# A change to a kernel

A Trainium2 kernel in Tile. Each change is traced through the code before it is run; then its result is given, and at the end why.

## The inputs

From the reference program:

~~~python
kernel_name = 'mk_hybrid_d1_jaxref_r8_3c020f'
~~~

The reference program's inputs, by name, type and shape:

~~~text
L0_attn_a_hidden_states: float32 [4, 512, 128]
L0_attn_a_rms1_w: float32 [128]
L0_attn_a_rms2_w: float32 [128]
L0_attn_a_in_proj_w: float32 [128, 512]
L0_attn_a_conv_w: float32 [256, 1, 4]
L0_attn_a_conv_b: float32 [256]
L0_attn_a_x_proj_w: float32 [256, 96]
L0_attn_a_dt_proj_w: float32 [64, 256]
L0_attn_a_dt_proj_b: float32 [256]
L0_attn_a_A_log: float32 [256, 16]
L0_attn_a_D_skip: float32 [256]
L0_attn_a_out_proj_w: float32 [256, 128]
L0_attn_a_router_w: float32 [128, 8]
L0_attn_a_Wg: float32 [8, 128, 512]
L0_attn_a_Wu: float32 [8, 128, 512]
L0_attn_a_Wd: float32 [8, 512, 128]
L0_attn_b_W_dq: float32 [64, 128]
L0_attn_b_W_uq: float32 [128, 64]
L0_attn_b_W_dkv: float32 [64, 128]
L0_attn_b_W_uk: float32 [128, 64]
L0_attn_b_W_uv: float32 [128, 64]
L0_attn_b_W_o: float32 [128, 128]
L0_ffn_w_gate: int32 [384, 128]
L0_ffn_w_up: int32 [384, 128]
L0_ffn_w_down: int32 [128, 384]
~~~

## The kernel

This version passes the check below.

~~~python
from contextlib import ExitStack
import concourse.bass as bass
import concourse.tile as tile
from concourse import mybir
from concourse.masks import make_identity
from concourse._compat import with_exitstack
F32 = mybir.dt.float32
I32 = mybir.dt.int32
BF16 = mybir.dt.bfloat16
AF = mybir.ActivationFunctionType
ALU = mybir.AluOpType
AX = mybir.AxisListType
PSUM = bass.MemoryType.PSUM
P = 128
B, L, C = 4, 512, 128
NT = L // P
EI, NS, KW, DTR = 256, 16, 4, 64
NE = EI // P
NEXP, FF = 8, 512
NFC = FF // P
HID = 384
NHC = HID // P
NH, HS, KVL = 16, 8, 64
NG = 4
EPS = 1e-5
BIG = 3.0e38
@with_exitstack
def block_kernel(ctx, tc, x, rms1_w, rms2_w, in_proj_w, conv_w, conv_b, x_proj_w,
                 dt_proj_w, dt_proj_b, A_log, D_skip, out_proj_w, router_w, Wg, Wu, Wd,
                 W_dq, W_dqT, W_uqT, W_dkvT, W_uk, W_uv, W_oT, w_gateT, w_upT, w_downT, out):
    nc = tc.nc
    const = ctx.enter_context(tc.tile_pool(name="const", bufs=1))
    keep = ctx.enter_context(tc.tile_pool(name="keep", bufs=B))
    small = ctx.enter_context(tc.tile_pool(name="small", bufs=4))
    experts = ExitStack()
    wpool = experts.enter_context(tc.tile_pool(name="experts", bufs=1))
    xs = []
    for b in range(B):
        xt = keep.tile([P, NT, C], F32, tag="x", name=f"x{b}")
        nc.sync.dma_start(xt, x[b].rearrange("(t p) c -> p t c", p=P))
        xs.append(xt)
    def load(name, shape, src, eng=None, dt=F32, pool=const):
        t = pool.tile(shape, dt, tag=name, name=name)
        (eng or nc.sync).dma_start(t, src)
        return t
    def column(v, n):
        return v.rearrange("(c p o) -> p c o", p=P, o=1)
    r1w = load("r1w", [P, 1, 1], column(rms1_w, 1), nc.scalar)
    w_in = load("w_in", [P, 2 * EI], in_proj_w, nc.scalar)
    cw = load("cw", [P, NE, KW], conv_w.rearrange("(c p) o k -> p c (o k)", p=P), nc.scalar)
    cb = load("cb", [P, NE, 1], column(conv_b, NE), nc.scalar)
    w_xp = load("w_xp", [P, NE, DTR + 2 * NS], x_proj_w.rearrange("(c p) m -> p c m", p=P), nc.scalar)
    w_dt = load("w_dt", [DTR, EI], dt_proj_w, nc.scalar)
    dtb = load("dtb", [P, NE, 1], column(dt_proj_b, NE), nc.scalar)
    A = load("A", [P, NE, NS], A_log.rearrange("(c p) n -> p c n", p=P), nc.scalar)
    Dk = load("Dk", [P, NE, 1], column(D_skip, NE), nc.scalar)
    w_op = load("w_op", [P, NE, C], out_proj_w.rearrange("(c p) m -> p c m", p=P))
    r2w = load("r2w", [P, 1, 1], column(rms2_w, 1))
    w_rt = load("w_rt", [P, NEXP], router_w)
    wg_m = load("wg_m", [P, NEXP, FF], Wg.rearrange("e p f -> p e f"), pool=wpool)
    wu_m = load("wu_m", [P, NEXP, FF], Wu.rearrange("e p f -> p e f"), pool=wpool)
    wd_m = load("wd_m", [P, NEXP, NFC, C], Wd.rearrange("e (c p) m -> p e c m", p=P), pool=wpool)
    ig = load("ig", [P, HID], w_gateT, dt=I32)
    iu = load("iu", [P, HID], w_upT, dt=I32)
    idn = load("idn", [P, NHC, C], w_downT.rearrange("(c p) m -> p c m", p=P), dt=I32)
    w_qk = const.tile([P, 2 * KVL], F32, tag="w_qk", name="w_qk")
    nc.sync.dma_start(w_qk[:, 0:KVL], W_dqT)
    nc.sync.dma_start(w_qk[:, KVL : 2 * KVL], W_dkvT)
    w_dq = load("w_dq", [KVL, C], W_dq)
    w_uq = load("w_uq", [KVL, C], W_uqT)
    w_uk = load("w_uk", [P, KVL], W_uk)
    w_uv = load("w_uv", [P, KVL], W_uv)
    w_o = load("w_o", [P, C], W_oT)
    ident = const.tile([P, P], F32, tag="ident", name="ident")
    make_identity(nc, ident)
    cmask = const.tile([P, P], F32, tag="cmask", name="cmask")
    nc.gpsimd.memset(cmask, 0.0)
    nc.gpsimd.affine_select(
        out=cmask, in_=cmask, pattern=[[-1, P]],
        compare_op=ALU.is_ge, fill=-BIG, base=0, channel_multiplier=1,
    )
    cmaskT = const.tile([P, P], F32, tag="cmaskT", name="cmaskT")
    nc.gpsimd.memset(cmaskT, 0.0)
    nc.gpsimd.affine_select(
        out=cmaskT, in_=cmaskT, pattern=[[1, P]],
        compare_op=ALU.is_ge, fill=-BIG, base=0, channel_multiplier=-1,
    )
    rank_i = const.tile([P, NEXP], I32, tag="rank_i", name="rank_i")
    nc.gpsimd.iota(rank_i, pattern=[[-1, NEXP]], base=NEXP, channel_multiplier=0)
    rank = const.tile([P, NEXP], F32, tag="rank", name="rank")
    nc.vector.tensor_copy(rank, rank_i)
    fwg = const.tile([P, HID], F32, tag="fwg", name="fwg")
    fwu = const.tile([P, HID], F32, tag="fwu", name="fwu")
    fwd = const.tile([P, NHC, C], F32, tag="fwd", name="fwd")
    def rsqrt(v, n):
        r = small.tile([P, n], F32, tag=f"rs{n}", name="rs_r")
        t = small.tile([P, n], F32, tag=f"rt{n}", name="rs_t")
        nc.vector.tensor_scalar(
            t.bitcast(I32), v.bitcast(I32), 1, None, ALU.logical_shift_right
        )
        nc.vector.tensor_scalar(
            r.bitcast(I32), t.bitcast(I32), -1.0, float(0x5F3759DF), ALU.mult, ALU.add
        )
        for _ in range(4):
            nc.vector.tensor_tensor(t, r, r, ALU.mult)
            nc.vector.scalar_tensor_tensor(t, t, -0.5, v, ALU.mult, ALU.mult)
            nc.vector.scalar_tensor_tensor(r, t, 1.5, r, ALU.add, ALU.mult)
        return r
    def moments(src):
        mv = small.tile([P, NT, 2], F32, tag="mv", name="mv")
        st = small.tile([P, NT, 6], F32, tag="st", name="st")
        for t in range(NT):
            nc.vector.bn_stats(st[:, t, :], src[:, t, :])
        for t in range(NT):
            nc.vector.bn_aggr(mv[:, t, :], st[:, t, :])
        return mv
    def layernorm(dst, src):
        mv = moments(src)
        v = small.tile([P, NT], F32, tag="v", name="ln_v")
        nc.vector.tensor_scalar(v, mv[:, :, 1], EPS, None, ALU.add)
        r = rsqrt(v, NT)
        for t in range(NT):
            nc.vector.tensor_scalar(
                dst[:, t, :], src[:, t, :], mv[:, t, 0:1], r[:, t : t + 1], ALU.subtract, ALU.mult
            )
    def rmsnorm(dst, src):
        mv = moments(src)
        v = small.tile([P, NT], F32, tag="v", name="rms_v")
        nc.vector.tensor_tensor(v, mv[:, :, 0], mv[:, :, 0], ALU.mult)
        nc.vector.scalar_tensor_tensor(v, v, EPS, mv[:, :, 1], ALU.add, ALU.add)
        r = rsqrt(v, NT)
        for t in range(NT):
            nc.vector.tensor_scalar(dst[:, t, :], src[:, t, :], r[:, t : t + 1], None, ALU.mult)
    def transposed(ps, dst, src, scale=None):
        pt = ps.tile([P, L], F32, tag="mm", name="pt")
        for t in range(NT):
            nc.tensor.transpose(pt[:, t * P : (t + 1) * P], src[:, t, :], ident)
        if scale is None:
            nc.scalar.copy(dst, pt)
        else:
            nc.scalar.activation(dst, pt, AF.Copy, scale=scale)
    hsT = [keep.tile([P, L], F32, tag="hsT", name=f"hsT{b}") for b in range(B)]
    base = [keep.tile([P, NT, C], F32, tag="base", name=f"base{b}") for b in range(B)]
    gates = [keep.tile([P, NT, NEXP], F32, tag="gates", name=f"gates{b}") for b in range(B)]
    nc.scalar.activation(A, A, AF.Exp)
    nc.vector.tensor_scalar(A, A, -1.0, None, ALU.mult)
    with ExitStack() as first:
        w1 = first.enter_context(tc.tile_pool(name="s1", bufs=1))
        w2 = first.enter_context(tc.tile_pool(name="s2", bufs=2))
        w3 = first.enter_context(tc.tile_pool(name="s3", bufs=3))
        ps_b = first.enter_context(tc.tile_pool(name="ps_b", bufs=2, space=PSUM))
        ps_y = first.enter_context(tc.tile_pool(name="ps_y", bufs=1, space=PSUM))
        ps = first.enter_context(tc.tile_pool(name="ps_m", bufs=2, space=PSUM))
        h0, xi, sz, dbc, delta, du = {}, {}, {}, {}, {}, {}
        def front(b):
            h0[b] = h = w2.tile([P, NT, C], F32, tag="h0", name=f"h0_{b}")
            layernorm(h, xs[b])
            hn = w1.tile([P, NT, C], F32, tag="hn", name="hn")
            rmsnorm(hn, h)
            hT = w1.tile([P, L], F32, tag="hT", name="hT")
            transposed(ps, hT, hn, r1w[:, 0, :])
            xp = w1.tile([P, NE, L + KW - 1], F32, tag="xp", name="xp")
            nc.gpsimd.memset(xp[:, :, 0 : KW - 1], 0.0)
            sz[b] = w2.tile([P, NE, L], F32, tag="sz", name=f"sz_{b}")
            for m in range(2 * NE):
                pm = ps.tile([P, L], F32, tag="mm", name="pm")
                nc.tensor.matmul(pm, w_in[:, m * P : (m + 1) * P], hT, start=True, stop=True)
                nc.scalar.copy(xp[:, m, KW - 1 :] if m < NE else sz[b][:, m - NE, :], pm)
            yield
            xi[b] = w2.tile([P, NE, L], F32, tag="xi", name=f"xi_{b}")
            for e in range(NE):
                xc = xi[b][:, e, :]
                nc.vector.tensor_scalar(xc, xp[:, e, 0:L], cw[:, e, 0:1], None, ALU.mult)
                for k in range(1, KW):
                    nc.vector.scalar_tensor_tensor(
                        xc, xp[:, e, k : k + L], cw[:, e, k : k + 1], xc, ALU.mult, ALU.add
                    )
            yield
            for e in range(NE):
                xc = xi[b][:, e, :]
                nc.scalar.activation(xc, xc, AF.Silu, bias=cb[:, e, :])
            nc.scalar.activation(sz[b], sz[b], AF.Silu)
            pm = ps.tile([P, L], F32, tag="mm", name="pdbc")
            for e in range(NE):
                nc.tensor.matmul(
                    pm[: DTR + 2 * NS, :], w_xp[:, e, :], xi[b][:, e, :],
                    start=(e == 0), stop=(e == NE - 1),
                )
            dbc[b] = w2.tile([DTR + 2 * NS, L], F32, tag="dbc", name=f"dbc_{b}")
            nc.scalar.copy(dbc[b], pm[: DTR + 2 * NS, :])
            yield
            y = w1.tile([P, NE, L], F32, tag="sp_y", name="sp_y")
            r = w1.tile([P, NE, L], F32, tag="sp_r", name="sp_r")
            d = w1.tile([P, NE, L], F32, tag="sp_d", name="sp_d")
            delta[b] = dl = w2.tile([P, NE, L], F32, tag="delta", name=f"delta_{b}")
            for e in range(NE):
                pd = ps.tile([P, L], F32, tag="mm", name="pd")
                nc.tensor.matmul(
                    pd, w_dt[:, e * P : (e + 1) * P], dbc[b][0:DTR, :], start=True, stop=True
                )
                nc.scalar.activation(y[:, e, :], pd, AF.Abs, bias=dtb[:, e, :])
                nc.scalar.activation(r[:, e, :], pd, AF.Relu, bias=dtb[:, e, :])
            nc.scalar.activation(y, y, AF.Exp, scale=-1.0)
            nc.scalar.activation(dl, y, AF.Ln, bias=1.0)
            nc.vector.tensor_scalar(d, y, 1.0, -1.0, ALU.add, ALU.add)
            nc.gpsimd.tensor_tensor(d, y, d, ALU.subtract)
            nc.vector.tensor_tensor(dl, dl, d, ALU.add)
            nc.vector.tensor_tensor(dl, dl, r, ALU.add)
            du[b] = w2.tile([P, NE, L], F32, tag="du", name=f"du_{b}")
            nc.gpsimd.tensor_tensor(du[b], dl, xi[b], ALU.mult)
        def scan(b, ahead):
            yp = ps_y.tile([P, NE, L], F32, tag="yp", name="yp")
            def accumulate(n, hc):
                for e in range(NE):
                    nc.tensor.matmul(
                        yp[:, e, :], ident, hc[:, e, :], start=(n == 0), stop=(n == NS - 1)
                    )
            late = []
            for n in range(NS):
                pb = ps_b.tile([P, L], F32, tag="pb", name="pb")
                pc = ps_b.tile([P, L], F32, tag="pc", name="pc")
                for i, pp in ((n, pb), (NS + n, pc)):
                    nc.tensor.matmul(
                        pp,
                        ident[DTR : DTR + 2 * NS, DTR + i : DTR + i + 1].to_broadcast([2 * NS, P]),
                        dbc[b][DTR : DTR + 2 * NS, :], start=True, stop=True,
                    )
                da = w3.tile([P, NE, L], F32, tag="da", name="da")
                for e in range(NE):
                    nc.scalar.activation(da[:, e, :], delta[b][:, e, :], AF.Exp, scale=A[:, e, n : n + 1])
                cs = w3.tile([P, L], F32, tag="cs", name="cs", bufs=2)
                nc.scalar.copy(cs, pc)
                bx = w3.tile([P, NE, L], F32, tag="bx", name="bx", bufs=2)
                nc.vector.tensor_tensor(
                    bx, du[b], pb.unsqueeze(1).to_broadcast([P, NE, L]), ALU.mult
                )
                hst = w3.tile([P, NE, L], F32, tag="hst", name="hst", bufs=2)
                for e in range(NE):
                    nc.vector.tensor_tensor_scan(
                        hst[:, e, :], da[:, e, :], bx[:, e, :], 0.0, ALU.mult, ALU.add
                    )
                hc = w3.tile([P, NE, L], F32, tag="hc", name="hc")
                nc.gpsimd.tensor_tensor(
                    hc, hst, cs.unsqueeze(1).to_broadcast([P, NE, L]), ALU.mult
                )
                if n % 3 == 1:
                    next(ahead, None)
                late.append((n, hc))
                if len(late) > 1:
                    accumulate(*late.pop(0))
            accumulate(*late.pop(0))
            return yp
        def close(b, yp):
            y = w1.tile([P, NE, L], F32, tag="sp_y", name="y")
            for e in range(NE):
                nc.vector.scalar_tensor_tensor(
                    y[:, e, :], xi[b][:, e, :], Dk[:, e, :], yp[:, e, :], ALU.mult, ALU.add
                )
            nc.gpsimd.tensor_tensor(y, y, sz[b], ALU.mult)
            po = ps.tile([P, NT, C], F32, tag="mm", name="po")
            for t in range(NT):
                for e in range(NE):
                    nc.tensor.matmul(
                        po[:, t, :], y[:, e, t * P : (t + 1) * P], w_op[:, e, :],
                        start=(e == 0), stop=(e == NE - 1),
                    )
            h2 = w2.tile([P, NT, C], F32, tag="h2", name="h2")
            nc.vector.tensor_tensor(h2, h0[b], po, ALU.add)
            nc.gpsimd.tensor_tensor(base[b], xs[b], h2, ALU.add)
            hs = w1.tile([P, NT, C], F32, tag="hs", name="hs")
            rmsnorm(hs, h2)
            transposed(ps, hsT[b], hs, r2w[:, 0, :])
            route(b)
        def route(b):
            pl = ps.tile([P, NT, NEXP], F32, tag="mm", name="pl")
            for t in range(NT):
                nc.tensor.matmul(
                    pl[:, t, :], hsT[b][:, t * P : (t + 1) * P], w_rt, start=True, stop=True
                )
            def tmp(name, n=NEXP):
                return small.tile([P, NT, n], F32, tag=name, name=name)
            def wide(a):
                return a.to_broadcast([P, NT, NEXP])
            lg = tmp("lg")
            nc.vector.tensor_copy(lg, pl)
            best = tmp("best", 1)
            ez = tmp("ez")
            key = tmp("key")
            first = tmp("first", 1)
            sel = tmp("sel")
            hot = tmp("hot")
            ranks = rank.unsqueeze(1).to_broadcast([P, NT, NEXP])
            nc.vector.tensor_reduce(best[:, :, 0], lg, AX.X, ALU.max)
            nc.vector.tensor_tensor(ez, lg, wide(best), ALU.subtract)
            nc.scalar.activation(ez, ez, AF.Exp)
            for k, hit in enumerate((sel, hot)):
                if k:
                    nc.vector.tensor_reduce(best[:, :, 0], lg, AX.X, ALU.max)
                nc.vector.tensor_tensor(key, lg, wide(best), ALU.is_equal)
                nc.vector.tensor_tensor(key, key, ranks, ALU.mult)
                nc.vector.tensor_reduce(first[:, :, 0], key, AX.X, ALU.max)
                nc.vector.tensor_tensor(hit, key, wide(first), ALU.is_equal)
                if not k:
                    nc.vector.scalar_tensor_tensor(lg, hit, -BIG, lg, ALU.mult, ALU.add)
            nc.vector.tensor_tensor(sel, sel, hot, ALU.add)
            tot = tmp("tot", 1)
            nc.vector.tensor_reduce(tot[:, :, 0], ez, AX.X, ALU.add)
            nc.vector.reciprocal(tot, tot)
            nc.vector.tensor_tensor(ez, ez, sel, ALU.mult)
            nc.vector.tensor_tensor(gates[b], ez, wide(tot), ALU.mult)
        for _ in front(0):
            pass
        for b in range(B):
            close(b, scan(b, front(b + 1) if b + 1 < B else iter(())))
    for to, of in ((fwg, ig), (fwu, iu), (fwd, idn)):
        nc.vector.tensor_scalar(to, of, 1.0 / 127.0, None, ALU.mult)
    def ffn(work, ps_g, ps_d, src, dst):
        xn = work.tile([P, NT, C], F32, tag="xn", name="xn")
        layernorm(xn, src)
        xT = work.tile([P, L], F32, tag="xT", name="xT")
        transposed(ps_d, xT, xn)
        yield
        hT = work.tile([P, NHC, L], F32, tag="fh", name="fh")
        for f in range(NHC):
            glu(work, ps_g, hT[:, f, :], fwg[:, f * P : (f + 1) * P], fwu[:, f * P : (f + 1) * P], xT)
        yield
        pd = ps_d.tile([P, L], F32, tag="mm", name="fpd")
        for f in range(NHC):
            nc.tensor.matmul(pd, fwd[:, f, :], hT[:, f, :], start=(f == 0), stop=(f == NHC - 1))
        yT = work.tile([P, L], F32, tag="yT", name="yT")
        nc.scalar.copy(yT, pd)
        yield
        pt = ps_d.tile([P, NT, C], F32, tag="mm", name="fpt")
        for t in range(NT):
            nc.tensor.transpose(pt[:, t, :], yT[:, t * P : (t + 1) * P], ident)
        nc.vector.tensor_tensor(dst, src, pt, ALU.add)
    def glu(work, ps_g, dst, wg, wu, xT):
        pg = ps_g.tile([P, L], F32, tag="pg", name="pg")
        pu = ps_g.tile([P, L], F32, tag="pu", name="pu")
        nc.tensor.matmul(pg, wg, xT, start=True, stop=True)
        nc.tensor.matmul(pu, wu, xT, start=True, stop=True)
        sg = work.tile([P, L], F32, tag="sg", name="sg", bufs=3)
        nc.scalar.activation(sg, pg, AF.Silu)
        nc.vector.tensor_tensor(dst, sg, pu, ALU.mult)
    with ExitStack() as third:
        w2 = third.enter_context(tc.tile_pool(name="m2", bufs=2))
        ps_g = third.enter_context(tc.tile_pool(name="ps_g", bufs=2, space=PSUM))
        ps_d = third.enter_context(tc.tile_pool(name="ps_d", bufs=2, space=PSUM))
        def down(b, e, hT):
            pd = ps_d.tile([P, NT, C], F32, tag="mm", name="mpd")
            for t in range(NT):
                for f in range(NFC):
                    nc.tensor.matmul(
                        pd[:, t, :], hT[:, f, t * P : (t + 1) * P], wd_m[:, e, f, :],
                        start=(f == 0), stop=(f == NFC - 1),
                    )
            ye = w2.tile([P, NT, C], F32, tag="ye", name="ye")
            nc.vector.tensor_tensor(
                ye, gates[b][:, :, e : e + 1].to_broadcast([P, NT, C]), pd, ALU.mult
            )
            nc.gpsimd.tensor_tensor(base[b], base[b], ye, ALU.add)
        late = []
        feed = None
        for b in range(B):
            for e in range(NEXP):
                hT = w2.tile([P, NFC, L], F32, tag="mh", name="mh")
                for f in range(NFC):
                    cols = slice(f * P, (f + 1) * P)
                    glu(w2, ps_g, hT[:, f, :], wg_m[:, e, cols], wu_m[:, e, cols], hsT[b])
                late.append((b, e, hT))
                if len(late) > 1:
                    down(*late.pop(0))
                if b and e in (1, 2, 3, 4):
                    if e == 1:
                        feed = ffn(w2, ps_g, ps_d, base[b - 1], xs[b - 1])
                    next(feed, None)
        down(*late.pop(0))
        for _ in ffn(w2, ps_g, ps_d, base[B - 1], xs[B - 1]):
            pass
    experts.close()
    with ExitStack() as fourth:
        w1 = fourth.enter_context(tc.tile_pool(name="a1", bufs=1))
        w2 = fourth.enter_context(tc.tile_pool(name="a2", bufs=2))
        dram = fourth.enter_context(tc.tile_pool(name="a_dram", bufs=2, space=bass.MemoryType.DRAM))
        ps = fourth.enter_context(tc.tile_pool(name="ps_a", bufs=1, space=PSUM))
        ps_s = fourth.enter_context(tc.tile_pool(name="ps_s", bufs=2, space=PSUM))
        ps_t = fourth.enter_context(tc.tile_pool(name="ps_t", bufs=2, space=PSUM))
        ps_o = fourth.enter_context(tc.tile_pool(name="ps_o", bufs=1, space=PSUM))
        identb = w1.tile([P, P], BF16, tag="identb", name="identb")
        nc.vector.tensor_copy(identb, ident)
        maskq = w1.tile([P, P], BF16, tag="maskq", name="maskq")
        nc.vector.tensor_copy(maskq, cmask)
        maskk = w1.tile([P, P], BF16, tag="maskk", name="maskk")
        nc.vector.tensor_copy(maskk, cmaskT)
        w_up = w1.tile([P, C], F32, tag="w_up", name="w_up")
        nc.vector.tensor_copy(w_up[0:KVL, :], w_uq)
        pk = ps.tile([P, L], F32, tag="mm", name="pk")
        nc.tensor.matmul(pk[:, 0:C], w_uq, w_dq, start=True, stop=True)
        m1 = w1.tile([P, C], F32, tag="m1", name="m1")
        nc.vector.tensor_copy(m1, pk[:, 0:C])
        pk = ps.tile([P, L], F32, tag="mm", name="pk")
        nc.tensor.matmul(pk[KVL:P, 0:C], w_uk, m1, start=True, stop=True)
        nc.vector.tensor_copy(w_up[KVL:P, :], pk[KVL:P, 0:C])
        pk = ps.tile([P, L], F32, tag="mm", name="pk")
        nc.tensor.matmul(pk[KVL:P, 0:C], w_uv, w_o, start=True, stop=True)
        veff = w1.tile([P, C], F32, tag="veff", name="veff")
        nc.vector.tensor_copy(veff[KVL:P, :], pk[KVL:P, 0:C])
        qs, ks, vs = [], [], []
        for i in range(2):
            qs.append(w1.tile([96, NH, L], BF16, tag=f"qs{i}", name=f"qs{i}"))
            k = w1.tile([96, NH, L], BF16, tag=f"ks{i}", name=f"ks{i}")
            nc.gpsimd.memset(k[64:96, :, :], -1.0)
            ks.append(k)
            va = w1.tile([P, NT, NH, 32], F32, tag=f"va{i}", name=f"va{i}")
            nc.gpsimd.memset(va, 0.0)
            nc.gpsimd.memset(va[:, :, :, HS : HS + 1], 1.0)
            vs.append(va)
        def three(parts, x, rest, early, late):
            early(parts[0], x)
            nc.vector.tensor_tensor(rest, x, parts[0], ALU.subtract)
            nc.vector.tensor_copy(parts[1], rest)
            late.tensor_tensor(parts[2], rest, parts[1], ALU.subtract)
        def project(b):
            xn = w2.tile([P, NT, C], F32, tag="axn", name="axn")
            layernorm(xn, xs[b])
            xT = w2.tile([P, L], F32, tag="axT", name="axT")
            transposed(ps, xT, xn)
            pq = ps.tile([P, L], F32, tag="mm", name="pq")
            nc.tensor.matmul(pq, w_qk, xT, start=True, stop=True)
            qk = w2.tile([P, L], F32, tag="qk", name="qk")
            nc.scalar.copy(qk, pq)
            for stack, rows in ((qs[b % 2], slice(0, KVL)), (ks[b % 2], slice(KVL, P))):
                pq = ps.tile([P, L], F32, tag="mm", name="pu")
                nc.tensor.matmul(pq, w_up[rows, :], qk[rows, :], start=True, stop=True)
                parts = w2.tile([P, 3, L], BF16, tag="parts", name="parts")
                rest = w2.tile([P, L], F32, tag="rest", name="rest")
                three([parts[:, i, :] for i in range(3)], pq, rest, nc.scalar.copy, nc.gpsimd)
                out_d = dram.tile([3, NH, HS, L], BF16, tag="parts_d", name="parts_d")
                nc.sync.dma_start(out_d.rearrange("i h d l -> (h d) i l"), parts)
                for i in range(3):
                    for j in range(3):
                        at = (3 * i + j) * HS
                        nc.sync.dma_start(
                            stack[at : at + HS, :, :],
                            out_d[j if rows.start == 0 else i].rearrange("h d l -> d h l"),
                        )
            va = vs[b % 2]
            pv = ps.tile([P, NT, C], F32, tag="mm", name="pv")
            for t in range(NT):
                nc.tensor.matmul(
                    pv[:, t, :], qk[KVL:P, t * P : (t + 1) * P], veff[KVL:P, :], start=True, stop=True
                )
            for t in range(NT):
                nc.vector.tensor_copy(
                    va[:, t, :, 0:HS], pv[:, t, :].rearrange("p (h d) -> p h d", d=HS)
                )
        NP9 = 9 * HS
        def maxima(b):
            q, k = qs[b % 2], ks[b % 2]
            mx = w2.tile([P, NT, NH], F32, tag="mx", name="mx")
            for t in range(NT):
                w = (t + 1) * P
                n = L // w
                for h0 in range(0, NH, n):
                    sc = ps_s.tile([P, L], F32, tag="sc", name="sc")
                    for h in range(h0, h0 + n):
                        c = (h - h0) * w
                        nc.tensor.matmul(
                            sc[:, c : c + w], q[0:NP9, h, t * P : w], k[0:NP9, h, 0:w],
                            start=True, stop=False,
                        )
                        nc.tensor.matmul(
                            sc[:, c + t * P : c + w], identb, maskq, start=False, stop=True
                        )
                    nc.vector.tensor_reduce(
                        mx[:, t, h0 : h0 + n],
                        sc[:, 0 : n * w].rearrange("p (h k) -> p h k", k=w), AX.X, ALU.max,
                    )
            parts = w2.tile([P, NT, 3, NH], BF16, tag="mparts", name="mparts")
            rest = w2.tile([P, NT, NH], F32, tag="mrest", name="mrest")
            three(
                [parts[:, :, i, :] for i in range(3)], mx, rest, nc.vector.tensor_copy, nc.vector
            )
            pm = ps.tile([3 * NH, L], BF16, tag="mm", name="pmx")
            for t in range(NT):
                nc.tensor.transpose(
                    pm[:, t * P : (t + 1) * P], parts[:, t].rearrange("p i h -> p (i h)"), identb
                )
            mT = w2.tile([3 * NH, L], BF16, tag="mT", name="mT")
            nc.vector.tensor_copy(mT, pm)
            m_d = dram.tile([3, NH, L], BF16, tag="m_d", name="m_d")
            nc.sync.dma_start(m_d.rearrange("i h l -> (i h) l"), mT)
            nc.sync.dma_start(q[NP9 : NP9 + 3, :, :], m_d)
        scale = float(HS) ** -0.5
        def attend(b):
            q, k, va = qs[b % 2], ks[b % 2], vs[b % 2]
            yn = w2.tile([P, NT, NH, HS], F32, tag="yn", name="yn")
            def exps(g):
                got = [{} for _ in range(4)]
                h0 = 4 * g
                for banks in (
                    [[(0, 0, 0)], [(1, 0, 0)]],
                    [[(0, 1, 0), (0, 3, L - P)], [(1, 1, 0), (1, 3, L - P)]],
                    [[(2, 0, 0)], [(3, 0, 0)]],
                    [[(2, 1, 0), (2, 3, L - P)], [(3, 1, 0), (3, 3, L - P)]],
                    [[(0, 2, 0), (1, 2, 2 * P)], [(2, 2, 0), (3, 2, 2 * P)]],
                ):
                    pt = ps_t.tile([P, 2, L], F32, tag="st", name="st")
                    p = w2.tile([P, 2, L], F32, tag="p", name="p", bufs=10)
                    for i, blocks in enumerate(banks):
                        for j, kt, c in blocks:
                            rows = slice(kt * P, (kt + 1) * P)
                            nc.tensor.matmul(
                                pt[:, i, c : c + L - kt * P], k[0 : NP9 + 3, h0 + j, rows],
                                q[0 : NP9 + 3, h0 + j, kt * P : L], start=True, stop=False,
                            )
                            nc.tensor.matmul(
                                pt[:, i, c : c + P], identb, maskk, start=False, stop=True
                            )
                            got[j][kt] = p[:, i, c : c + L - kt * P]
                    nc.scalar.activation(p, pt, AF.Exp, scale=scale)
                return got
            def weigh(g, got):
                po = ps_o.tile([P, L], F32, tag="po", name="po")
                for kt in range(NT):
                    for j in range(4):
                        nc.tensor.matmul(
                            po[32 * j : 32 * j + 32, kt * P : L], va[:, kt, 4 * g + j, :],
                            got[j][kt], start=(kt == 0), stop=(kt == NT - 1),
                        )
                yT = w2.tile([P, L], F32, tag="ayT", name="ayT")
                nc.scalar.copy(yT, po)
                return yT
            def divide(g, yT):
                pt = ps.tile([P, NT, 4, 32], F32, tag="mm", name="pyt")
                for t in range(NT):
                    nc.tensor.transpose(
                        pt[:, t].rearrange("p h r -> p (h r)"), yT[:, t * P : (t + 1) * P], ident
                    )
                rec = w2.tile([P, NT, 4, 1], F32, tag="rec", name="rec")
                nc.vector.reciprocal(rec, pt[:, :, :, HS : HS + 1])
                nc.vector.tensor_tensor(
                    yn[:, :, 4 * g : 4 * g + 4, :],
                    rec.to_broadcast([P, NT, 4, HS]), pt[:, :, :, 0:HS], ALU.mult,
                )
            tiles = {}
            sums = {}
            for g in range(NG + 2):
                if g < NG:
                    tiles[g] = exps(g)
                if 1 <= g <= NG:
                    sums[g - 1] = weigh(g - 1, tiles.pop(g - 1))
                if g >= 2:
                    divide(g - 2, sums.pop(g - 2))
            nc.gpsimd.tensor_tensor(
                base[b], xs[b], yn.rearrange("p t h d -> p t (h d)"), ALU.add
            )
        project(0)
        maxima(0)
        for b in range(B):
            if b + 1 < B:
                project(b + 1)
                maxima(b + 1)
            attend(b)
    with ExitStack() as fifth:
        w2 = fifth.enter_context(tc.tile_pool(name="f2", bufs=2))
        ps_g = fifth.enter_context(tc.tile_pool(name="ps_g2", bufs=2, space=PSUM))
        ps_d = fifth.enter_context(tc.tile_pool(name="ps_d2", bufs=2, space=PSUM))
        steps = []
        for b in range(B):
            o = w2.tile([P, NT, C], F32, tag="o", name="o")
            f = ffn(w2, ps_g, ps_d, base[b], o)
            next(f)
            next(f)
            steps.append((b, f, o))
            while len(steps) > (1 if b + 1 < B else 0):
                i, g, res = steps.pop(0)
                for _ in g:
                    pass
                nc.sync.dma_start(out[i].rearrange("(t p) c -> p t c", p=P), res)
_A = "L0_attn_a_"
_B = "L0_attn_b_"
_F = "L0_ffn_"
_INS = [
    ("x", _A + "hidden_states", False),
    ("rms1_w", _A + "rms1_w", False),
    ("rms2_w", _A + "rms2_w", False),
    ("in_proj_w", _A + "in_proj_w", False),
    ("conv_w", _A + "conv_w", False),
    ("conv_b", _A + "conv_b", False),
    ("x_proj_w", _A + "x_proj_w", False),
    ("dt_proj_w", _A + "dt_proj_w", False),
    ("dt_proj_b", _A + "dt_proj_b", False),
    ("A_log", _A + "A_log", False),
    ("D_skip", _A + "D_skip", False),
    ("out_proj_w", _A + "out_proj_w", False),
    ("router_w", _A + "router_w", False),
    ("Wg", _A + "Wg", False),
    ("Wu", _A + "Wu", False),
    ("Wd", _A + "Wd", False),
    ("W_dq", _B + "W_dq", False),
    ("W_dqT", _B + "W_dq", True),
    ("W_uqT", _B + "W_uq", True),
    ("W_dkvT", _B + "W_dkv", True),
    ("W_uk", _B + "W_uk", False),
    ("W_uv", _B + "W_uv", False),
    ("W_oT", _B + "W_o", True),
    ("w_gateT", _F + "w_gate", True),
    ("w_upT", _F + "w_up", True),
    ("w_downT", _F + "w_down", True),
]
def kernel(**inputs):
    import numpy as _np
    import concourse.bacc as _bacc
    import concourse.tile as _tile
    from concourse import mybir as _mybir
    from concourse.bass_utils import run_bass_kernel_spmd as _run
    nc = _bacc.Bacc("TRN2", target_bir_lowering=False, num_devices=1)
    arrays, args = {}, []
    for name, of, flip in _INS:
        a = _np.asarray(inputs[of])
        a = _np.ascontiguousarray(a.T if flip else a)
        arrays[f"in_{name}_dram"] = a
        args.append(nc.dram_tensor(f"in_{name}_dram", a.shape, _mybir.dt.from_np(a.dtype), kind="ExternalInput").ap())
    args.append(nc.dram_tensor("out_0_dram", (B, L, C), F32, kind="ExternalOutput").ap())
    with _tile.TileContext(nc) as tc:
        block_kernel(tc, *args)
    r = _run(nc, [arrays], core_ids=[0])
    return r.results[0]["out_0_dram"]
~~~

## The check

Each version is built for the chip and then run in the instruction-level simulator with its race detector on. The run must end, and the outputs must be finite and agree with the reference within bounds. A version can fail by a data race, a semaphore race, a deadlock, NaN or inf, wrong values, a read of memory that it has not written, or a refusal by the build. The simulator fills memory that was never written with NaN and refuses most reads of bytes that still belong to an earlier tile. Tile gives a tile its slot at its first write; tiles of one tag take their slots in the order in which the code first writes them, while other ready work may be reordered; a deadlock over slots is found when the kernel is built. The race detector takes semaphore waits and drains, with what follows from them, as order. Queue order serves between TensorE's matmuls and transposes, except in the row-tile case below; on another engine it does not order a compute instruction's write after an earlier compute instruction's read, whatever the distance. It also counts as data races, when nothing orders them, two engines on one PSUM bank and 32-partition quadrant, reads included; two matmuls from different row tiles of one tiling mode into one bank and quadrant; and two Pool instructions in which different Q7 cores both read or both write the same 16 partitions, the cores being counted from each operand's start partition. A wait on an engine's compute instruction covers its earlier compute instructions. Most reads of SBUF or PSUM bytes last written under another tensor's name are refused, padding included.

## Change 1, to the kernel above

~~~diff
--- before.py
+++ after.py
@@ -89,6 +89,14 @@
     nc.gpsimd.iota(rank_i, pattern=[[-1, NEXP]], base=NEXP, channel_multiplier=0)
     rank = const.tile([P, NEXP], F32, tag="rank", name="rank")
     nc.vector.tensor_copy(rank, rank_i)
+    below = const.tile([3, L], BF16, tag="below", name="below")
+    nc.gpsimd.memset(below, -1.0)
+    identb = const.tile([P, P], BF16, tag="identb", name="identb")
+    nc.vector.tensor_copy(identb, ident)
+    maskq = const.tile([P, P], BF16, tag="maskq", name="maskq")
+    nc.vector.tensor_copy(maskq, cmask)
+    maskk = const.tile([P, P], BF16, tag="maskk", name="maskk")
+    nc.vector.tensor_copy(maskk, cmaskT)
     fwg = const.tile([P, HID], F32, tag="fwg", name="fwg")
     fwu = const.tile([P, HID], F32, tag="fwu", name="fwu")
     fwd = const.tile([P, NHC, C], F32, tag="fwd", name="fwd")
@@ -386,35 +394,35 @@
         ps_s = fourth.enter_context(tc.tile_pool(name="ps_s", bufs=2, space=PSUM))
         ps_t = fourth.enter_context(tc.tile_pool(name="ps_t", bufs=2, space=PSUM))
         ps_o = fourth.enter_context(tc.tile_pool(name="ps_o", bufs=1, space=PSUM))
-        identb = w1.tile([P, P], BF16, tag="identb", name="identb")
-        nc.vector.tensor_copy(identb, ident)
-        maskq = w1.tile([P, P], BF16, tag="maskq", name="maskq")
-        nc.vector.tensor_copy(maskq, cmask)
-        maskk = w1.tile([P, P], BF16, tag="maskk", name="maskk")
-        nc.vector.tensor_copy(maskk, cmaskT)
         w_up = w1.tile([P, C], F32, tag="w_up", name="w_up")
-        nc.vector.tensor_copy(w_up[0:KVL, :], w_uq)
+        by_head = w_up.rearrange("p (d h) -> p h d", h=NH)
+        nc.vector.tensor_copy(by_head[0:KVL], w_uq.rearrange("p (h d) -> p h d", d=HS))
         pk = ps.tile([P, L], F32, tag="mm", name="pk")
         nc.tensor.matmul(pk[:, 0:C], w_uq, w_dq, start=True, stop=True)
         m1 = w1.tile([P, C], F32, tag="m1", name="m1")
         nc.vector.tensor_copy(m1, pk[:, 0:C])
         pk = ps.tile([P, L], F32, tag="mm", name="pk")
         nc.tensor.matmul(pk[KVL:P, 0:C], w_uk, m1, start=True, stop=True)
-        nc.vector.tensor_copy(w_up[KVL:P, :], pk[KVL:P, 0:C])
+        nc.vector.tensor_copy(
+            by_head[KVL:P], pk[KVL:P, 0:C].rearrange("p (h d) -> p h d", d=HS)
+        )
         pk = ps.tile([P, L], F32, tag="mm", name="pk")
         nc.tensor.matmul(pk[KVL:P, 0:C], w_uv, w_o, start=True, stop=True)
         veff = w1.tile([P, C], F32, tag="veff", name="veff")
         nc.vector.tensor_copy(veff[KVL:P, :], pk[KVL:P, 0:C])
         qs, ks, vs = [], [], []
         for i in range(2):
+            va = w1.tile([P, NT, NH, 32], F32, tag=f"va{i}", name=f"va{i}")
+            nc.any.memset(va, 0.0)
+            nc.any.memset(va[:, :, :, HS : HS + 1], 1.0)
+            vs.append(va)
             qs.append(w1.tile([96, NH, L], BF16, tag=f"qs{i}", name=f"qs{i}"))
             k = w1.tile([96, NH, L], BF16, tag=f"ks{i}", name=f"ks{i}")
-            nc.gpsimd.memset(k[64:96, :, :], -1.0)
+            nc.sync.dma_start(
+                k[9 * HS : 9 * HS + 3, :, :], below.unsqueeze(1).to_broadcast([3, NH, L])
+            )
             ks.append(k)
-            va = w1.tile([P, NT, NH, 32], F32, tag=f"va{i}", name=f"va{i}")
-            nc.gpsimd.memset(va, 0.0)
-            nc.gpsimd.memset(va[:, :, :, HS : HS + 1], 1.0)
-            vs.append(va)
+        NP9 = 9 * HS
         def three(parts, x, rest, early, late):
             early(parts[0], x)
             nc.vector.tensor_tensor(rest, x, parts[0], ALU.subtract)
@@ -435,14 +443,24 @@
                 parts = w2.tile([P, 3, L], BF16, tag="parts", name="parts")
                 rest = w2.tile([P, L], F32, tag="rest", name="rest")
                 three([parts[:, i, :] for i in range(3)], pq, rest, nc.scalar.copy, nc.gpsimd)
-                out_d = dram.tile([3, NH, HS, L], BF16, tag="parts_d", name="parts_d")
-                nc.sync.dma_start(out_d.rearrange("i h d l -> (h d) i l"), parts)
-                for i in range(3):
+                if rows.start == 0:
+                    parts_d = dram.tile([3, HS, NH, L], BF16, tag="q_d", name="q_d")
+                    nc.sync.dma_start(parts_d.rearrange("j d h l -> (d h) j l"), parts)
+                    for i in range(3):
+                        nc.sync.dma_start(
+                            stack[3 * HS * i : 3 * HS * (i + 1)].rearrange("r h l -> r (h l)"),
+                            parts_d.rearrange("j d h l -> (j d) (h l)"),
+                        )
+                else:
+                    parts_d = dram.tile([3, 3, HS, NH, L], BF16, tag="k_d", name="k_d")
                     for j in range(3):
-                        at = (3 * i + j) * HS
                         nc.sync.dma_start(
-                            stack[at : at + HS, :, :],
-                            out_d[j if rows.start == 0 else i].rearrange("h d l -> d h l"),
+                            parts_d[:, j].rearrange("i d h l -> (d h) i l"), parts
+                        )
+                    for i in range(3):
+                        nc.sync.dma_start(
+                            stack[3 * HS * i : 3 * HS * (i + 1)].rearrange("r h l -> r (h l)"),
+                            parts_d[i].rearrange("j d h l -> (j d) (h l)"),
                         )
             va = vs[b % 2]
             pv = ps.tile([P, NT, C], F32, tag="mm", name="pv")
@@ -454,7 +472,6 @@
                 nc.vector.tensor_copy(
                     va[:, t, :, 0:HS], pv[:, t, :].rearrange("p (h d) -> p h d", d=HS)
                 )
-        NP9 = 9 * HS
         def maxima(b):
             q, k = qs[b % 2], ks[b % 2]
             mx = w2.tile([P, NT, NH], F32, tag="mx", name="mx")
@@ -467,11 +484,13 @@
                         c = (h - h0) * w
                         nc.tensor.matmul(
                             sc[:, c : c + w], q[0:NP9, h, t * P : w], k[0:NP9, h, 0:w],
-                            start=True, stop=False,
+                            start=(h == h0), stop=False, skip_group_check=True,
                         )
-                        nc.tensor.matmul(
-                            sc[:, c + t * P : c + w], identb, maskq, start=False, stop=True
-                        )
+                    nc.tensor.matmul(
+                        sc[:, 0 : n * w].rearrange("p (h k) -> p h k", k=w)[:, :, t * P : w],
+                        identb, maskq.unsqueeze(1).to_broadcast([P, n, P]),
+                        start=False, stop=True, skip_group_check=True,
+                    )
                     nc.vector.tensor_reduce(
                         mx[:, t, h0 : h0 + n],
                         sc[:, 0 : n * w].rearrange("p (h k) -> p h k", k=w), AX.X, ALU.max,
@@ -512,12 +531,18 @@
                             rows = slice(kt * P, (kt + 1) * P)
                             nc.tensor.matmul(
                                 pt[:, i, c : c + L - kt * P], k[0 : NP9 + 3, h0 + j, rows],
-                                q[0 : NP9 + 3, h0 + j, kt * P : L], start=True, stop=False,
-                            )
-                            nc.tensor.matmul(
-                                pt[:, i, c : c + P], identb, maskk, start=False, stop=True
+                                q[0 : NP9 + 3, h0 + j, kt * P : L],
+                                start=(c == 0), stop=False, skip_group_check=True,
                             )
                             got[j][kt] = p[:, i, c : c + L - kt * P]
+                        n, step = len(blocks), blocks[-1][2] // P or 1
+                        nc.tensor.matmul(
+                            pt[:, i].rearrange("p (a c) -> p a c", c=P)[
+                                :, 0 : step * (n - 1) + 1 : step, :
+                            ],
+                            identb, maskk.unsqueeze(1).to_broadcast([P, n, P]),
+                            start=False, stop=True, skip_group_check=True,
+                        )
                     nc.scalar.activation(p, pt, AF.Exp, scale=scale)
                 return got
             def weigh(g, got):
~~~

### Trace

1. Hunks in order.
- H1: new `const` tiles `below` [3, 512] bf16 (Pool memset −1.0), and `identb`, `maskq`, `maskk` moved from `a1` to `const`.
- H2: `w_up` columns written through the view `by_head` in (d h) order. The `va` memsets become `nc.any`. The Pool memset of `k[64:96]` becomes a DMA from `below` into `k[72:75]`. `NP9` moves up.
- H3: DRAM staging splits into tags `q_d` [3,8,16,512] and `k_d` [3,3,8,16,512]; three 24-row loads per stack replace nine 8-row loads.
- H4: the old `NP9` line is removed.
- H5: `maxima`, tag `sc` (pool `ps_s`): `start` only on head `h0`, one mask matmul per bank.
- H6: `exps`, tag `st` (pool `ps_t`, two banks per tile): `start=(c == 0)`, one mask matmul per bank.

2. H1, space. The `const` pool lives through every phase, so the growth lands in the first phase too. Added per partition: `below` 1024 B plus 3 × 256 B = 1792 B. Does the first phase still fit? Per-partition bytes, unpadded:
- `const` before the change: r1w 4, w_in 2048, cw 32, cb 8, w_xp 768, w_dt 1024, dtb 8, A 128, Dk 8, w_op 1024, r2w 4, w_rt 32, ig/iu/idn 4608, w_qk 512, w_dq 512, w_uq 512, w_uk 256, w_uv 256, w_o 512, ident/cmask/cmaskT 1536, rank_i/rank 64, fwg/fwu/fwd 4608: 18464.
- `keep` × 4: x, hsT, base 8192 each, gates 512: 25088.
- `small` × 4: rs 16, rt 16, mv 32, st 96, v 16, five tags of 128, three of 16, giving 864 × 4 = 3456.
- `experts`: 3 × 16384 = 49152.
- `s1`: hn 2048, hT 2048, xp 4120, sp_y/sp_r/sp_d 12288, hs 2048: 22552.
- `s2` × 2: h0 2048, sz 4096, xi 4096, dbc 2048, delta 4096, du 4096, h2 2048, giving 22528 × 2 = 45056.
- `s3`: da 12288, cs 4096, bx 8192, hst 8192, hc 12288: 45056.
Old total 208824; new total 210616. The Trainium skill (SBUF — State Buffer) gives about 208 KiB usable. The margin falls from about 4,000 to about 2,200 B. Rounding each tile up to 32 B adds about 96 + 12 in `const`, 320 in `small` and 8 in `xp`, near 440 B, leaving roughly 1800 B. The sum fits; coarser padding or further reservations cannot be counted from these lines.

3. H1, writers. `ident`, `cmask`, `cmaskT` are written above the moved copies, so each bf16 tile is filled under its own name before the fourth phase reads it. `below` is written from partition 0 over 3 partitions by Pool in SBUF. Its Pool neighbour is the `iota` into `rank_i`, also starting at partition 0, so core 0 owns partitions 0–15 in both: no core mismatch.

4. H2, `by_head`. Element [p, h, d] sits at column d·16 + h; the source `"p (h d) -> p h d"` reads column h·8 + d. For h=1, d=2: source column 10 goes to column 33. All 128 columns are covered once, rows 0:64 and 64:128 both. The matmul `w_up[rows, :]` then yields output partition d·16 + h, which matches `(d h)` in both DRAM stores. The PSUM read of `pk[KVL:P]` keeps its partition step in dim 0.

5. H2, the −1 rows. Rows 72:75 of `k` are written by DMA, each of 16 heads taking a 1024 B run of `below`. The Trainium skill (DMA: Bandwidth & Descriptors) allows a source to repeat; the destination names each element once, both sides are bf16, and the zero step lies in a free dim. Are rows 64:72 and 75:96 now unwritten? The load at i=2 writes rows 48:72; matmuls read `k[0:NP9]` = 0:72 and `k[0 : NP9 + 3]` = 0:75. Rows 75:96 are never read. The removed memset ordered itself before the row 64:72 loads, an overlap that no longer exists. `project` never touches 72:75, so the −1 survives b=2, 3.

6. H2, `nc.any.memset`. Both writes go to the same tile `va`, both start at partition 0, and Tile orders the overlapping second write whichever engine is chosen. SBUF is legal for all candidates. `NP9` is defined before any function runs.

7. H3, row contents. Old: row (3i+j)·8 + d holds q part j, k part i. New q: every i loads `(j d)`, so row 24i + 8j + d holds part j. New k: `parts_d[:, j]` receives all parts for each j, and `parts_d[i]` loads part i into rows 24i + 8j + d. For i=2, j=1, d=0: row 56 holds q part 1, k part 2, as before. The merges are contiguous: in `parts_d[:, j]`, d step 8192 = 16 × 512; in `parts_d[i]`, j step 65536 = 8 × 8192. All of `k_d` is written (j = 0, 1, 2) before the loads, and Tile's access history orders load after store. Each tag is written and fully read inside one `project`.

8. H5, written-bits. The Trainium skill (PSUM — Partial Sum Buffer) states that a start clears the bits of the whole bank on the quadrants written, and that a matmul without it overwrites where bits are clear and adds where set; groups need disjoint columns. All outputs span 128 partitions.
- t=0: w=128, n=4. Head h0 starts at 0:128; heads at 128, 256, 384 overwrite. The mask view [:, :, 0:128] covers 512 columns and adds.
- t=1: w=256, n=2. Columns 0:256, 256:512; mask on 128:256 and 384:512, equal to the old `c + t*P : c + w`.
- t=2: w=384, n=1, mask 256:384; the reduce reads 0:384 only.
- t=3: w=512, mask 384:512.
Every masked column was set by a score matmul earlier in the TensorE queue, and the moving operand holds at most 512 columns.

9. H6, written-bits. Each `pt[:, i]` is one 2 KiB bank, and each bank's first block has c=0, so it starts.
- [(0,0,0)]: columns 0:512; n=1, step 0 or 1 = 1, slice 0:1, mask 0:128.
- [(0,1,0),(0,3,384)]: 0:384 started, 384:512 overwritten; step 3, slice 0:4:3, mask at 0:128 and 384:512.
- [(0,2,0),(1,2,256)]: 0:256, 256:512; step 2, slice 0:3:2, mask at 0:128 and 256:384.
These equal the old `c : c + P`. Bank i=0 is finished before bank 1 starts, and the start of bank 1 clears only its own bank. All 1024 columns are written before the Exp reads them.

10. Operand legality. The mask matmuls take a moving operand with a zero step in a free dim, read in runs of 128 bf16, and a stepped output inside one bank; n·128 elements match on both sides (512, 256, 128). `skip_group_check=True` stands on every matmul of the shared groups, the closing ones included. The builder's handling of a zero-step moving operand is not printed here; partitions come from dim 0 in each operand.

11. Weighing. Layouts, row contents and mask positions reproduce the old values, and no unwritten byte is read. The remaining risks are build refusals: first-phase SBUF at 210616 B against about 208 KiB, then the broadcast moving operand. The riskiest new access is the unstarted score matmul sharing a bank, closed by `start=(h == h0)` and `start=(c == 0)` with disjoint columns. The version is expected to pass.

Verdict before the run: it passes the check (chance of passing: 77 in 100).

### Result

The version passed the check. It also gave the right result on a Trainium2 chip.

## Why change 1 passed

A near version produced NaN or inf:

~~~text
NonfiniteError: dt.float32@st_4718_set:[[1024, 128], [1, 1024]]_acted has 8036 nonfinite elements, 6.1309814453125%
~~~

From that version to this one:

~~~diff
--- before.py
+++ after.py
@@ -485,5 +485,5 @@
                         nc.tensor.matmul(
                             sc[:, c : c + w], q[0:NP9, h, t * P : w], k[0:NP9, h, 0:w],
-                            start=True, stop=False, skip_group_check=True,
+                            start=(h == h0), stop=False, skip_group_check=True,
                         )
                     nc.tensor.matmul(
@@ -533,5 +533,5 @@
                                 pt[:, i, c : c + L - kt * P], k[0 : NP9 + 3, h0 + j, rows],
                                 q[0 : NP9 + 3, h0 + j, kt * P : L],
-                                start=True, stop=False, skip_group_check=True,
+                                start=(c == 0), stop=False, skip_group_check=True,
                             )
                             got[j][kt] = p[:, i, c : c + L - kt * P]
~~~

The fragile place is the merged mask matmul. Several score blocks share one PSUM bank, and now a single `start=False` matmul adds `maskq` or `maskk` onto all of them afterwards. The deciding rule is in the Trainium skill, "PSUM — Partial Sum Buffer": a starting matmul clears the written-bits of the whole bank, and a matmul without start adds where the bit is set and overwrites where it is clear. `start=(h == h0)` and `start=(c == 0)` start each bank once, so every block keeps its bits until the mask is added.

The near version had `start=True` on every score matmul. In `maxima` at t=0 (n=4) and t=1 (n=2), each later head cleared the earlier heads' bits, so the mask overwrote their diagonal scores with 0 or −BIG; at t=0 the maximum became 0 for three heads of four. In `exps`, k·q minus a maximum that is too low likely overflowed the Exp, which fits the message: 8036 nonfinite elements in the activated `st_4718_set`, 6.13% of 128 × 1024 = 131072. The same fault in `exps` alone writes 0 or −BIG, finite after Exp (not run separately). The kernel before the change also had `start=True` per head, protected by adding each mask before the next start.

The trace in hindsight. One count in step 2 is false: rounding each tile up to 32 B adds 128 B in `const` (five tiles of 4 or 8 B), 384 B in `small` (six 16 B tags, four buffers each) and 8 B in `xp`, 520 B in all and not near 440, which leaves about 1,700 B; its conclusion that the sum fits stands. Steps 8 and 9 decided it: one start per bank, disjoint columns, mask positions equal to the old ones; step 11 named the two `start` lines that separate this version from the near one. The sums of step 2 recount to 208824, 210616 and a margin of about 2,200 B. Step 2 rested on unprinted padding and reservations, step 10 on the builder's unprinted handling of a zero-step moving operand. The build, the simulator pass and the chip run settle both for these shapes.

To carry over. When per-block accumulating matmuls into one PSUM bank are merged into a single later matmul without start, check that on each 32-partition quadrant only the first matmul into that bank carries start and that the blocks there use disjoint columns.
